# A change to a kernel

A Trainium2 kernel in raw Bass. Each change is traced through the code before it is run; then its result is given, and at the end why.

## The inputs

From the reference program:

~~~python
kernel_name = 'mk_lm_tower_d1_tok_ids512_r4_daef56'
~~~

The reference program's inputs, by name, type and shape:

~~~text
x: int32 [16, 256]
fside_BS_position: float32 [16, 256]
L0_tok_embeddings: float32 [3072, 128]
L0_tok_centers: float32 [3072]
L0_tok_log_variances: float32 [3072]
L0_attn_W_DQ: float32 [128, 64]
L0_attn_W_UQ: float32 [64, 256]
L0_attn_W_QR: float32 [64, 256]
L0_attn_W_DKV: float32 [128, 128]
L0_attn_W_UK: float32 [128, 64]
L0_attn_W_UV: float32 [128, 128]
L0_attn_W_KR: float32 [128, 64]
L0_attn_W_VR: float32 [128, 512]
L0_attn_W_O: float32 [512, 128]
L0_attn_q_ln_w: float32 [64]
L0_attn_kv_ln_w: float32 [128]
L0_attn_q_head_norm_w: float32 [64]
L0_attn_k_head_norm_w: float32 [64]
L0_ffn_w1: float32 [64, 128, 256]
L0_ffn_b1: float32 [64, 256]
L0_ffn_w2: float32 [64, 256, 128]
L0_ffn_b2: float32 [64, 128]
L0_ffn_router_w: float32 [128, 64]
L0_ffn_router_b: float32 [64]
~~~

## The kernel

This version passes the check below. Parts that the changes do not touch are left out, as marked.

~~~python
from contextlib import ExitStack
import numpy as np
import concourse.bass as bass
from concourse import mybir
F32 = mybir.dt.float32
F32R = mybir.dt.float32r
I32 = mybir.dt.int32
ACT = mybir.ActivationFunctionType
ALU = mybir.AluOpType
AX = mybir.AxisListType
P = 128
BATCH, SEQ, DIM = 16, 256, 128
TOKENS = BATCH * SEQ
TILES = TOKENS // P
# ... lines 15 to 18 left out
HEADS, KV, HD, DN, DR = 8, 2, 64, 32, 32
GROUP = HEADS // KV
LQ, LKV = 64, 128
EXPERTS, HIDDEN, ACTIVE = 64, 256, 42
# ... lines 23 to 27 left out
GT = 512
GROUPS = 4
SWEEP_TOKENS = GROUPS * GT
SWEEPS = TOKENS // SWEEP_TOKENS
WRING = 4
# ... lines 33 to 37 left out
SPILL = BLOCKS * SLOTS
ROWS = SPILL + TOKENS
QUAD = 4
# ... lines 41 to 45 left out
NH = HEADS + KV
def after(eng, sem, value):
    if not isinstance(value, int) or value > 0:
        eng.wait_ge(sem, value)
# ... lines 50 to 60 left out
    def link(instruction):
        mark(instruction)
        settle()
# ... lines 64 to 72 left out
def in_range(t, n):
    return not isinstance(t, int) or 0 <= t < n
def lm_tower(nc, tok, pos, emb, centers, logvar, w_dq, w_uq, w_qr, w_dkv, w_uk, w_uv, w_kr, w_vr, w_o,
# ... lines 76 to 78 left out
    mixed_rows = nc.dram_tensor("mixed_rows", [SPILL, DIM], F32, kind="Internal").ap()
    with ExitStack() as whole:
        scattered = whole.enter_context(nc.semaphore("scattered"))
        rows_back = [whole.enter_context(nc.semaphore(f"rows_back{q}")) for q in range(TILES // QUAD)]
        def keep(name, shape, dt=F32):
            return whole.enter_context(nc.sbuf_tensor(name, shape, dt))
        h = keep("h", [P, TILES, DIM])
        ident = keep("ident", [P, P])
        ones_row = keep("ones_row", [1, P])
        mv = keep("mv", [P, TILES, 2])
        rstd = keep("rstd", [P, TILES])
        ones = keep("ones", [P, P])
        with ExitStack() as attention:
# ... lines 92 to 108 left out
            causal = part("causal", [P, P])
            wsum = part("wsum", [P, TILES])
            rsum = part("rsum", [P, TILES])
            source = part("source", [P, TILES], I32)
            mixed = part("mixed", [P, HRING, QUAD, DIM])
            stored = [attention.enter_context(nc.semaphore(f"mixed_stored{k}")) for k in range(HRING)]
            w_loaded = attention.enter_context(nc.semaphore("w_loaded"))
# ... lines 116 to 126 left out
            with ExitStack() as mid:
                qk = mid.enter_context(nc.sbuf_tensor("qk", [P, TILES, NH, HD], F32))
                v_all = mid.enter_context(nc.sbuf_tensor("v_all", [P, TILES, KV * HD], F32))
                rms = mid.enter_context(nc.sbuf_tensor("rms", [P, TILES, NH], F32))
                qkn = mid.enter_context(nc.sbuf_tensor("qkn", [P, 2, NH, HD], F32))
                v_s = mid.enter_context(nc.sbuf_tensor("v_s", [P, 2, 2, KV * HD], F32))
                q_t = mid.enter_context(nc.sbuf_tensor("q_t", [P, 2, GROUP, P], F32))
                k_t = mid.enter_context(nc.sbuf_tensor("k_t", [P, 2, SEQ], F32))
                neg_max = mid.enter_context(nc.sbuf_tensor("neg_max", [P, 4, HEADS], F32))
# ... lines 136 to 148 stand in the diff
            comb_t = last.enter_context(nc.sbuf_tensor("comb_t", [EXPERTS, TOKENS], F32))
            f = expert_buffers(nc, last)
            loader = ExpertLoads(f, comb_rows, w1, b1, w2, b2_rev)
            b1_t = last.enter_context(nc.sbuf_tensor("b1_t", [P, HIDDEN // P, EXPERTS], F32))
            act_out = last.enter_context(nc.sbuf_tensor("act_out", [P, 2, HIDDEN // P, GT], F32))
            scaled = last.enter_context(nc.sbuf_tensor("scaled", [P, WRING, HIDDEN // P, GT], F32))
            block = last.enter_context(nc.Block(name="route_experts"))
# ... lines 156 to 158 left out
def load_attention(sp, w, loaded, w_dq, w_uq, w_qr, w_dkv, w_uk, w_uv, w_kr, w_vr, w_o, q_ln, kv_ln, q_hn, k_hn,
                   rope_cos, rope_sin):
    def load(to, source):
        sp.dma_start(to, source).then_inc(loaded, 16)
        issued.append(to)
    issued = []
    half = DR // 2
# ... lines 166 to 185 left out
    for c in range(2):
        at = slice(c * half, (c + 1) * half)
# ... lines 188 to 190 left out
def embed_buffers(nc, ctx):
    def sb(name, shape):
        return ctx.enter_context(nc.sbuf_tensor(name, shape, F32))
# ... lines 194 to 198 left out
def embed_by_block(nc, tok, pos, centers, logvar, emb, e, ident, ones, ones_row, causal, npos, wsum, rsum, source, flag,
                   by_slot, mixed, mixed_rows, stored, scattered, load_weights):
    QUADS = TILES // QUAD
    LOADS = SLOT_TILES // QUAD
    table = e["table"]
    with ExitStack() as ctx:
        def sb(name, shape, dt=F32):
            return ctx.enter_context(nc.sbuf_tensor("b_" + name, shape, dt))
        def sem(name):
            handle = ctx.enter_context(nc.semaphore("b_" + name))
            numbers.append(handle.num)
            return handle
# ... lines 211 to 234 left out
        slot = sb("slot", [P, TILES])
        dest = sb("dest", [P, TILES], I32)
        square = sb("square", [P, 2, QUAD, P])
# ... lines 238 to 273 left out
        squared = sem("squared")
# ... lines 275 to 289 left out
        block = ctx.enter_context(nc.Block(name="by_block"))
# ... lines 291 to 294 left out
        def _(sp):
# ... lines 296 to 302 left out
            sp.dma_start(by_slot[0:SPILL, :].rearrange("(s p) d -> p s d", p=P),
                         zeros[:].unsqueeze(1).broadcast_to([P, SLOT_TILES, P])).then_inc(cleared, 16)
# ... lines 305 to 310 left out
            for i in range(LOADS):
                at = slice(i * QUAD * P, (i + 1) * QUAD * P)
                sp.dma_start(gauss_s[:, i * QUAD:(i + 1) * QUAD, :],
                             by_slot[at, :].rearrange("(s p) d -> p s d", p=P)).then_inc(slots_in[i], 16)
# ... lines 315 to 321 left out
        def _(pool):
            pool.memset(ident[:], 0.0).then_inc(consts, 1)
# ... lines 324 to 489 left out
        def _(pe):
# ... lines 491 to 493 left out
            pe.transpose(ps_a[:, TILES:2 * TILES], abs_rows[:], ident[0:TILES, 0:TILES]).then_inc(pos_turned, 1)
            def gather(q):
                pe.wait_ge(found_block, q + 1)
                if q >= 2:
                    pe.wait_ge(z_ready, q - 1)
                for k in range(QUAD):
                    t = q * QUAD + k
                    last = pe.matmul(of_tile(q, k), is_block[:, t * P:(t + 1) * P],
                                     blocks[:].rearrange("b a j -> b (a j)"), start=True, stop=True)
                last.then_inc(gathered, 1)
# ... lines 504 to 539 left out
def embed_general(nc, e, h, ident, npos, wsum_out, rsum_out, source, mixed_rows, stored, flag_of, spent):
    RING = 4
    PC = CHUNKS // PARTS
    cent, neg_prec, table = (e[k] for k in ("cent", "neg_prec", "table"))
    with ExitStack() as ctx:
        def sb(name, shape, dt=F32):
            return ctx.enter_context(nc.sbuf_tensor("g_" + name, shape, dt))
        def sem(name):
            return ctx.enter_context(nc.semaphore("g_" + name))
# ... lines 549 to 559 left out
        squared = sem("squared")
# ... lines 561 to 570 left out
        block = ctx.enter_context(nc.Block(name="g_embed"))
# ... lines 572 to 577 left out
        def _(act):
            def square(t, r):
                if in_range(t, TILES):
                    after(act, chosen, t - (RING - 1))
                    act.activation(z[:, r, :], cent[:], ACT.Square, bias=npos[:, bass.ds(t, 1)]).then_inc(squared, 1)
# ... lines 583 to 596 left out
            def body(act):
# ... lines 598 to 602 left out
                act.dma_start(mixed_rows[0:TOKENS, :].rearrange("(t p) d -> p t d", p=P), h[:]).then_inc(rows_out, 16)
# ... lines 604 to 606 left out
        def _(pool):
            def step(t, r):
                pool.wait_ge(squared, t + 1)
# ... lines 610 to 652 left out
        def _(pe):
            def turn(t, r, k):
                if in_range(t, TILES):
                    pe.wait_ge(chosen, t + 1)
                    after(pe, copied, (t - 1) * PARTS + (k + 1))
                    for c in range(PC):
                        at = (k * PC + c) * P
# ... lines 660 to 672 left out
                    turn(t, r, k)
                    multiply(t - 1, (r - 1) % 2, k)
            def body(pe):
                repeat(pe, step, TILES, RING)
# ... lines 677 to 683 stand in the diff
    half = DR // 2
    K_NOPE, V_AT = slice(0, KV * DN), slice(KV * DN, KV * (DN + HD))
    W_RES = slice(C_KR, C_COLS)
    RES_COLS = C_COLS - C_KR
    KR_AT, RES_AT = slice(0, KV * DR), slice(KV * DR, RES_COLS)
    KV_COLS = KV * (DN + HD)
    SS_KV, SS_Q = 2 * P, 2 * P + QUAD
    with ExitStack() as ctx:
        def sb(name, shape, dt=F32):
            return ctx.enter_context(nc.sbuf_tensor("p_" + name, shape, dt))
        def sem(name):
            return signals.enter_context(nc.semaphore("p_" + name))
# ... lines 696 to 715 left out
        turned_cos = sb("turned_cos", [P, 2, NH, DR])
        turned_sin = sb("turned_sin", [P, 2, NH, DR])
        sq = sb("sq", [P, 4, NH, HD])
        hs = sb("hs", [P, 2, QUAD, NH])
# ... lines 720 to 743 left out
        roped = sem("roped")
        squared = sem("squared")
        head_sums = sem("head_sums")
        hs_ready = sem("hs_ready")
# ... lines 748 to 762 stand in the diff
                dve.wait_ge(head_sums, (q + 1) * QUAD)
                dve.scalar_tensor_tensor(out=hs[:, b, :, 0:HEADS], in0=hs[:, b, :, 0:HEADS], scalar=1.0 / HD,
                                         in1=eps_q[:, b].unsqueeze(2).broadcast_to([P, QUAD, HEADS]),
                                         op0=ALU.mult, op1=ALU.add)
                dve.tensor_scalar(hs[:, b, :, HEADS:NH], hs[:, b, :, HEADS:NH], 1.0 / HD, RMS_EPS, ALU.mult,
                                  ALU.add).then_inc(hs_ready, 1)
        def head_rms(dve, q):
            if in_range(q, QUADS):
                dve.wait_ge(h_rooted, q + 1)
                dve.reciprocal(rms[:, q * QUAD:(q + 1) * QUAD, :], h_root[:]).then_inc(rms_ready, 1)
        @block.gpsimd
# ... lines 774 to 800 stand in the diff
                if in_range(q, QUADS):
                    act.wait_ge(var_ready, q + 1)
                    act.activation(x_root[:, q % 2], var_eps[:, q % 2], ACT.Sqrt).then_inc(x_rooted, 1)
            def norm_x(q):
                if in_range(q, QUADS):
                    act.wait_ge(ln_ready, q + 1)
                    after(act, x_turned, q)
                    for k in range(QUAD):
                        last = act.activation(xn[:, k, :], h[:, q * QUAD + k, :], ACT.Identity,
                                              scale=rstd[:, q % 2, k:k + 1], bias=shift[:, q % 2, k:k + 1])
                    last.then_inc(x_normed, 1)
            def copy_x(q):
                if in_range(q, QUADS):
                    act.wait_ge(x_turned, q + 1)
                    act.activation(x_t[:, q % 2], ps_xkv[:], ACT.Copy).then_inc(x_copied, 1)
# ... lines 816 to 823 left out
            def root_kv(q):
                if in_range(q, QUADS):
                    act.wait_ge(kv_mean_ready, q + 1)
                    act.activation(kv_root[:], kv_mean[:], ACT.Sqrt).then_inc(kv_rooted, 1)
            def copy_tile(n):
                if in_range(n, TILES):
# ... lines 830 to 836 left out
                    act.activation(qk[:, t, HEADS:NH, 0:DN], k_nope, ACT.Copy, scale=rms_of)
                    act.activation(qk[:, t, HEADS:NH, DN:HD], k_rope, ACT.Copy)
                    act.activation(v_all[:, t, :], ps_rkv[:, b, RES_COLS:RES_COLS + KV_COLS][:, V_AT], ACT.Copy,
                                   scale=rms_of).then_inc(tile_copied, 1)
            act.activation(warm[:], wsum[:, 0:1], ACT.Sqrt)
            root_x(0)
# ... lines 843 to 860 stand in the diff
            def statistics(q):
                if in_range(q, QUADS):
                    b, at = q % 2, slice(q * QUAD, (q + 1) * QUAD)
                    dve.wait_ge(rows_back[q], 16 * QUAD)
                    for k in range(QUAD):
                        last = dve.bn_stats(stats[:, k, :], h[:, q * QUAD + k, :])
                    link(last)
                    for k in range(QUAD):
                        last = dve.bn_aggr(mean_var[:, b, k, :], stats[:, k, :])
                    link(last)
                    dve.tensor_tensor(var_eps[:, b], mean_var[:, b, :, 1], eps_w[:, at], ALU.add
                                      ).then_inc(var_ready, 1)
            def deviations(q):
                if in_range(q, QUADS):
                    b = q % 2
                    dve.wait_ge(x_rooted, q + 1)
                    link(dve.reciprocal(rstd[:, b], x_root[:, b]))
                    dve.scalar_tensor_tensor(out=shift[:, b], in0=mean_var[:, b, :, 0], scalar=-1.0, in1=rstd[:, b],
                                             op0=ALU.mult, op1=ALU.mult).then_inc(ln_ready, 1)
            def latent_means(q):
                if in_range(q, QUADS):
                    after(dve, hs_ready, q - 1)
                    dve.wait_ge(ss_ready, q + 1)
                    dve.tensor_scalar(eps_q[:, q % 2], ps_cqs[:, SS_Q:SS_Q + QUAD], RMS_EPS / LQ, RMS_EPS * RMS_EPS,
                                      ALU.mult, ALU.add)
                    dve.tensor_scalar(kv_mean[:], ps_cqs[:, SS_KV:SS_KV + QUAD], 1.0 / LKV, RMS_EPS, ALU.mult, ALU.add
                                      ).then_inc(kv_mean_ready, 1)
            def latent_rms(q):
# ... lines 889 to 910 stand in the diff
                for g in range(2):
                    mark(dve.memset(halves[g * LQ:(g + 1) * LQ, k:k + 1], float(g == k)))
            dve.wait_ge(w_loaded, 16 * LOADS_OF_ATTENTION)
            dve.tensor_scalar(w["q"][:], w["q_in"][:], w["qln"][:, 0:1], None, ALU.mult)
            dve.tensor_scalar(w["kv"][:], w["kv_in"][:], w["kvln"][:, 0:1], None, ALU.mult)
            dve.scalar_tensor_tensor(out=w["k_scale"][:], in0=w["hn"][:, 0:1], scalar=float(HD) ** -0.5,
                                     in1=w["hn"][:, 1:2], op0=ALU.mult, op1=ALU.mult)
            dve.wait_ge(vr_turned, 1)
            dve.tensor_copy(vr_t[:].rearrange("p j d -> p (j d)"), ps_q[:, 0, :]).then_inc(vr_copied, 1)
            dve.wait_ge(m_ready, 1)
            dve.tensor_copy(w["latent"][:, C_RES:C_COLS], ps_rkv[:, 0, 0:DIM]).then_inc(w_ready, 1)
            statistics(0)
# ... lines 923 to 944 stand in the diff
            pe.wait_ge(w_loaded, 16 * LOADS_OF_ATTENTION)
            for j in range(GROUP):
                last = pe.transpose(ps_q[:, 0, j * P:(j + 1) * P], w["vr_in"][:, j].rearrange("k g d -> k (g d)"),
                                    ident[:])
# ... lines 949 to 979 left out
            def pair(n):
                if in_range(n, TILES):
# ... lines 982 to 991 left out
                    for m in range(2):
                        k, slot = ORDER[(n + m) % QUAD], (n + m) % SLOTS_OF
                        at = slice(k * P, (k + 1) * P)
# ... lines 995 to 999 left out
            for s in range(QUADS + 1):
                first = (s - 1) * QUAD
                pair(first)
                latents(s)
                pair(first + 2)
                sums(s)
# ... lines 1006 to 1020 stand in the diff
        def sb(name, shape, dt=F32):
            return ctx.enter_context(nc.sbuf_tensor(name, shape, dt))
        def sem(name):
            return signals.enter_context(nc.semaphore(name))
# ... lines 1025 to 1027 left out
        stats = sb("a_stats", [P, 6])
        mv_ring = sb("a_mv_ring", [P, 4, 2])
        warm = sb("a_warm", [P, 1])
        ps_qy = ctx.enter_context(nc.psum_tensor("ps_qy", [P, GROUP, P], F32))
# ... lines 1032 to 1037 stand in the diff
        k_copied = sem("k_copied")
        scored = sem("scored")
        masked = sem("masked")
        max_ready = sem("max_ready")
# ... lines 1042 to 1050 left out
        y_added = sem("y_added")
# ... lines 1052 to 1066 left out
        def _(act):
# ... lines 1068 to 1087 left out
            def copy_mv(u):
                if in_range(u, UNITS):
                    act.wait_ge(mv_ready, u + 4)
                    act.activation(mv[:, bass.ds(u, 4), :], mv_ring[:], ACT.Copy).then_inc(mv_copied, 1)
# ... lines 1092 to 1107 left out
        def _(pool):
            def norm_qk(u, r):
                if in_range(u, UNITS):
                    after(pool, q_turned, u - 1)
                    pool.tensor_tensor(qkn[:, r % 2], qk[:, u], rms[:, bass.ds(u, 1), :]
                                       .rearrange("p a n -> p (a n)").unsqueeze(2).broadcast_to([P, NH, HD]),
                                       ALU.mult).then_inc(qk_normed, 1)
            def copy_v(u, r):
                if in_range(u, UNITS):
                    q, s = r % 2, r // 2 % 2
                    after(pool, mixed, u - 2 - q)
                    pool.tensor_copy(v_s[:, s, q, :], v_all[:, u, :]).then_inc(v_ready, 1)
            def norm_p(u, r):
                if in_range(u, UNITS):
                    keys = (r % 2 + 1) * P
                    pool.wait_ge(rinv_ready, u + 1)
                    pool.tensor_tensor(sm[:, r, :, 0:keys], sm[:, r, :, 0:keys],
                                       rinv[:, r, :].unsqueeze(2).broadcast_to([P, HEADS, keys]), ALU.mult
                                       ).then_inc(p_normed, 1)
            def step(u, r):
# ... lines 1128 to 1133 stand in the diff
            def copy_q(u, r):
                if in_range(u, UNITS):
                    dve.wait_ge(q_turned, u + 1)
                    dve.tensor_copy(q_t[:, r % 2], ps_qy[:]).then_inc(q_copied, 1)
# ... lines 1138 to 1141 left out
            def add_y(u):
                if in_range(u, UNITS):
                    dve.wait_ge(y_ready, u + 1)
                    dve.tensor_tensor(h[:, u, :], h[:, u, :], ps_qy[:, 0, :], ALU.add).then_inc(y_added, 1)
# ... lines 1146 to 1163 left out
            def invert(u, r):
                if in_range(u, UNITS):
                    dve.wait_ge(exp_done, u + 1)
                    dve.reciprocal(rinv[:, r, :], rowsum[:, r, :]).then_inc(rinv_ready, 1)
            def statistics(u, slot):
                if in_range(u, UNITS):
                    hold(dve, y_added, u + 1)
                    if not isinstance(u, int) or u > 0:
                        hold(dve, mv_ready, u)
                    dve.bn_stats(stats[:], h[:, u, :]).then_inc(stats_ready, 1)
                    if slot == 0:
                        after(dve, mv_copied, u // 4)
                    hold(dve, stats_ready, u + 1)
                    dve.bn_aggr(mv_ring[:, slot, :], stats[:]).then_inc(mv_ready, 1)
# ... lines 1178 to 1192 left out
        def _(pe):
# ... lines 1194 to 1216 left out
            def turn_k(u, r):
                if in_range(u, UNITS):
                    pe.wait_ge(qk_normed, u + 1)
# ... lines 1220 to 1223 left out
            def mix(u, r):
                if in_range(u, UNITS):
# ... lines 1226 to 1232 left out
                    for k in range(q + 1):
                        for g in range(KV):
                            at = slice(g * HD, (g + 1) * HD)
# ... lines 1236 to 1239 left out
            def score(u, r):
                if in_range(u, UNITS):
# ... lines 1242 to 1245 left out
                    for n in (n for pair in range(GROUP) for n in (pair, pair + GROUP)):
                        at = slice(n // GROUP * HD, (n // GROUP + 1) * HD)
# ... lines 1248 to 1262 left out
            pe.wait_ge(res_added, TILES)
            all_steps(pe, step)
def route(nc, block, signals, h, ident, ones_row, router_rev, router_b_rev, mv, rstd, x_hi, x_lo, comb_t, comb_rows, f,
          b1_t, loader):
    QT = GT // P
    QUADS = TILES // QT
    HC = HIDDEN // P
    with ExitStack() as ctx:
        def sb(name, shape, dt=F32):
            return ctx.enter_context(nc.sbuf_tensor(name, shape, dt))
        def sem(name):
            return signals.enter_context(nc.semaphore(name))
        rw = sb("rw", [P, EXPERTS])
        rb = sb("rb", [1, EXPERTS])
        shifted = sb("r_shifted", [P, TILES])
        root = sb("r_root", [P, TILES])
        shift = sb("r_shift", [P, TILES])
        warm = sb("r_warm", [P, 1])
        xn = sb("r_xn", [P, 2, QT, DIM])
        x_s = sb("x_s", [P, 2, GT])
        comb = sb("comb", [P, 2, QT, EXPERTS])
        neg_max = sb("r_neg_max", [P, 2, QT])
        e1 = sb("e1", [P, 2, QT, EXPERTS])
        s1 = sb("s1", [P, 2, QT])
        neg_s1 = sb("neg_s1", [P, QT])
        neg_r1 = sb("neg_r1", [P, 2, QT])
        neg_p = sb("neg_p", [P, 2, QT, EXPERTS])
        e2 = sb("e2", [P, 2, QT, EXPERTS])
        left = sb("left", [P, QT, EXPERTS])
        low = sb("low", [P, QT, 8])
        top = sb("top", [P, 2, QT, EXPERTS])
        s2 = sb("s2", [P, QT])
# ... lines 1295 to 1300 stand in the diff
        rooted = sem("r_rooted")
        ln_step = sem("r_ln_step")
        ln_ready = sem("r_ln_ready")
# ... lines 1304 to 1316 left out
        comb_ready = sem("comb_ready")
        comb_turned = sem("comb_turned")
        comb_copied = sem("comb_copied")
# ... lines 1320 to 1333 left out
        def copy_comb(act, q):
            if in_range(q, QUADS):
                act.wait_ge(comb_turned, q + 1)
                act.activation(comb_t[:, cols(q)], ps_c[0:EXPERTS, q % 2], ACT.Copy).then_inc(comb_copied, 1)
# ... lines 1338 to 1345 left out
        def _(sp):
            sp.dma_start(rw[:], router_rev).then_inc(loads, 16)
            sp.dma_start(rb[:], router_b_rev.rearrange("(a n) -> a n", a=1)).then_inc(loads, 16)
            def write_rows(q):
                sp.wait_ge(comb_copied, q + 1)
                sp.dma_start(comb_rows[:, cols(q)], comb_t[:, cols(q)]).then_inc(f["rows_out"], 16)
# ... lines 1352 to 1356 left out
            sp.wait_ge(f["rows_out"], 16 * GROUPS)
# ... lines 1358 to 1362 left out
        def _(act):
# ... lines 1364 to 1374 left out
            def copy_x(q):
                if in_range(q, QUADS):
                    b = q % 2
                    act.wait_ge(turned, q + 1)
                    after(act, x_used, q - 1)
                    act.activation(x_s[:, b], ps_x[:, b], ACT.Copy).then_inc(x_copied, 1)
                    act.activation(x_hi[:, cols(q)], ps_x[:, b], ACT.Copy).then_inc(hi_ready, 1)
# ... lines 1382 to 1422 left out
        def _(dve):
            dve.tensor_scalar(shifted[:], mv[:, :, 1], LN_EPS, None, ALU.add).then_inc(var_eps, 1)
# ... lines 1425 to 1429 left out
            def maximum(q):
                if in_range(q, QUADS):
                    b = q % 2
                    dve.wait_ge(logits, q + 1)
                    dve.tensor_reduce(neg_max[:, b], ps_l[:, b, 0:QT * EXPERTS].rearrange("p (k e) -> p k e", k=QT),
                                      AX.X, ALU.max, negate=True).then_inc(max_ready, 1)
# ... lines 1436 to 1445 left out
            def choose(q):
# ... lines 1447 to 1452 left out
                for n, (taken, op) in enumerate(rounds):
                    source = left if taken else neg_p[:, b]
                    for half, tiles in enumerate(halves):
                        if n:
                            dve.wait_ge(top_step, before + 2 * (n - 1) + half + 1)
# ... lines 1458 to 1521 left out
        def last_turn(pe):
            turn_comb(pe, QUADS - 1)
        return last_weights, last_comb, last_turn, b1_copied, hi_ready, x_used, exp_one, comb_copied
def expert_buffers(nc, ctx):
    def sb(name, shape, dt=F32):
        return ctx.enter_context(nc.sbuf_tensor(name, shape, dt))
    def sem(name):
        return ctx.enter_context(nc.semaphore(name))
    return {
        "w_raw": sb("w_raw", [P, WRING, 2, HIDDEN]),
        "w_hi": sb("w_hi", [P, WRING, 2, HIDDEN], F32R),
# ... lines 1533 to 1535 left out
        "b2_rows": sb("b2_rows", [EXPERTS, DIM]),
        "b1_in": sem("b1_in"),
        "b2_in": sem("b2_in"),
# ... lines 1539 to 1544 left out
class ExpertLoads:
    def __init__(self, f, comb_rows, w1, b1, w2, b2_rev):
        self.f, self.comb_rows, self.w1, self.b1, self.w2, self.b2_rev = f, comb_rows, w1, b1, w2, b2_rev
    def biases(self, sp):
        sp.dma_start(self.f["b1_rows"][:], self.b1).then_inc(self.f["b1_in"], 16)
        sp.dma_start(self.f["b2_rows"][:], self.b2_rev).then_inc(self.f["b2_in"], 16)
# ... lines 1551 to 1555 left out
    def row(self, sp, w, e, r):
        row = self.comb_rows[bass.ds(EXPERTS - 1 - e, 1), bass.ds(w * SWEEP_TOKENS, SWEEP_TOKENS)]
        sp.dma_start(self.f["c_row"][:, r, :], row.broadcast_to([P, SWEEP_TOKENS])).then_inc(self.f["row_in"][r], 16)
def split_weights(pool, f, e, r, loaded, free=None):
    w_raw, w_hi, w_lo = f["w_raw"], f["w_hi"], f["w_lo"]
# ... lines 1561 to 1563 left out
    pool.tensor_copy(w_hi[:, r], w_raw[:, r]).then_inc(f["hi_copied"], 1)
    pool.wait_ge(f["hi_copied"], e + 1)
    pool.tensor_tensor(w_lo[:, r], w_raw[:, r], w_hi[:, r].bitcast(F32), ALU.subtract).then_inc(f["w_split"], 1)
def experts(nc, block, signals, h, ident, x_hi, x_lo, comb_t, f, loader, b1_t, act_out, scaled, routed, out):
    LAG = 4
    RING = LAG
    STEPS = GROUPS * EXPERTS
    BODY = GROUPS * WRING
    ROUNDS = EXPERTS // WRING
    HC = HIDDEN // P
    GTILES = GT // P
    with ExitStack() as ctx:
        def sb(name, shape, dt=F32):
            return ctx.enter_context(nc.sbuf_tensor(name, shape, dt))
        def sem(name):
            return signals.enter_context(nc.semaphore(name))
        w_hi, w_lo, c_row, b2_rows, b2_in, row_in, w_split = (
            f[k] for k in ("w_hi", "w_lo", "c_row", "b2_rows", "b2_in", "row_in", "w_split"))
        s_hi = sb("s_hi", [P, RING, HC, GT], F32R)
# ... lines 1583 to 1586 left out
        ps_y = ctx.enter_context(nc.psum_tensor("f_ps_y", [P, GROUPS, GT], F32))
        hidden = sem("hidden")
        gelu_done = sem("gelu_done")
        scaled_ready = sem("scaled_ready")
        hi_ready = sem("s_hi_ready")
        lo_ready = sem("s_lo_ready")
        summed = sem("summed")
        y_copied = sem("y_copied")
        y_turned = sem("y_turned")
        y_added = sem("f_y_added")
# ... lines 1597 to 1602 stand in the diff
            def load(w, e, r):
                hold(sp, w_split, w * EXPERTS + e - (WRING - 1))
                loader.weights(sp, e, r)
                hold(sp, scaled_ready, (w * EXPERTS + e) * GROUPS - (WRING - 1) * GROUPS)
                loader.row(sp, w, e, r)
            def store(w):
                for g in range(GROUPS):
                    sp.wait_ge(y_added, w * GROUPS + g + 1)
# ... lines 1611 to 1616 left out
            sp.wait_ge(f["rows_out"], 16 * (TOKENS // GT))
# ... lines 1618 to 1623 left out
            sp.wait_ge(stored, 16 * SWEEPS * GROUPS)
# ... lines 1625 to 1636 left out
        def _(act):
# ... lines 1638 to 1643 left out
            def high(S, r, reuse):
                act.wait_ge(scaled_ready, S + 1)
                if reuse:
                    act.wait_ge(summed, S - (LAG - 1))
                act.activation(s_hi[:, r % RING], scaled[:, r % RING], ACT.Copy).then_inc(hi_ready, 1)
            def copy_y(w, g):
                act.wait_ge(summed, w * STEPS + (STEPS - GROUPS + g + 1))
                act.activation(y_t[:, g, :], ps_y[:, g, :], ACT.Copy).then_inc(y_copied, 1)
            act.activation(warm[:], ident[:, 0:1], ACT.Gelu)
            act.wait_ge(b1_copied, 1)
# ... lines 1654 to 1668 stand in the diff
                        high(start + i * BODY + (r - 1), (r - 1) % BODY, True)
            high(SWEEPS * STEPS - 1, BODY - 1, True)
            for g in range(GROUPS):
                copy_y(SWEEPS - 1, g)
        @block.vector
        def _(dve):
            def scale(S, rows_loaded, r, reuse):
# ... lines 1676 to 1678 left out
                if reuse:
                    dve.wait_ge(lo_ready, S - (RING - 1))
                dve.wait_ge(gelu_done, S + 1)
# ... lines 1682 to 1684 left out
            def low(S, r):
                dve.wait_ge(hi_ready, S + 1)
                dve.tensor_tensor(s_lo[:, r % RING], scaled[:, r % RING], s_hi[:, r % RING].bitcast(F32), ALU.subtract
                                  ).then_inc(lo_ready, 1)
            def add_y(w, g):
                dve.wait_ge(y_turned, w * GROUPS + (g + 1))
                tiles = slice(w * (GROUPS * GTILES) + g * GTILES, w * (GROUPS * GTILES) + (g + 1) * GTILES)
                dve.tensor_tensor(h[:, tiles, :], h[:, tiles, :], ps_y[:, g, :].rearrange("p (t d) -> p t d", d=DIM),
                                  ALU.add).then_inc(y_added, 1)
            for w in range(SWEEPS):
# ... lines 1695 to 1705 stand in the diff
                        low(start + i * BODY + (r - 1), (r - 1) % BODY)
            low(SWEEPS * STEPS - 1, BODY - 1)
            for g in range(GROUPS):
                add_y(SWEEPS - 1, g)
        @block.tensor
        def _(pe):
            def tokens(w, g):
                return slice(w * SWEEP_TOKENS + g * GT, w * SWEEP_TOKENS + (g + 1) * GT)
            def first(S, e, w, r, reuse):
# ... lines 1715 to 1717 left out
                if reuse:
                    pe.wait_ge(gelu_done, S - 1)
                for c in range(HC):
                    at = slice(c * P, (c + 1) * P)
                    to = ps_h[:, r % 2, c, :]
                    pe.matmul(to, w_hi[:, k, 0, at], x_hi[:, tokens(w, g)], start=True, stop=False)
# ... lines 1724 to 1741 stand in the diff
                    last = pe.transpose(ps_y[:, g, t * P:(t + 1) * P], y_t[:, g, t * P:(t + 1) * P], ident[:])
                last.then_inc(y_turned, 1)
# ... lines 1744 to 1776 stand in the diff
def kernel(**inputs):
    import concourse.bacc as _bacc
    from concourse.bass_utils import run_bass_kernel_spmd as _run
    half = DR // 2
    inv_freq = 1.0 / 500000.0 ** (np.arange(0, DR, 2, dtype=np.float32) / DR)
    freqs = np.outer(np.arange(SEQ, dtype=np.float32), inv_freq)
    cos, sin = np.cos(freqs).astype(np.float32), np.sin(freqs).astype(np.float32)
# ... lines 1784 to 1811 left out
~~~

## The check

Each version is built for the chip and then run in the instruction-level simulator with its race detector on. The run must end, and the outputs must be finite and agree with the reference within bounds. A version can fail by a data race, a semaphore race, a deadlock, NaN or inf, wrong values, a read of memory that it has not written, or a refusal by the build. The simulator fills memory that was never written with NaN and refuses most reads of bytes that still belong to an earlier tile. The race detector takes semaphore waits and drains, with what follows from them, as order. Queue order serves between TensorE's matmuls and transposes, except in the row-tile case below; on another engine it does not order a compute instruction's write after an earlier compute instruction's read, whatever the distance. It also counts as data races, when nothing orders them, two engines on one PSUM bank and 32-partition quadrant, reads included; two matmuls from different row tiles of one tiling mode into one bank and quadrant; and two Pool instructions in which different Q7 cores both read or both write the same 16 partitions, the cores being counted from each operand's start partition. A wait on an engine's compute instruction covers its earlier compute instructions. Most reads of SBUF or PSUM bytes last written under another tensor's name are refused, padding included.

## Change 1, to the kernel above

~~~diff
--- before.py
+++ after.py
@@ -136,13 +136,12 @@
                 rowsum = mid.enter_context(nc.sbuf_tensor("rowsum", [P, 4, HEADS], F32))
                 rinv = mid.enter_context(nc.sbuf_tensor("rinv", [P, 4, HEADS], F32))
                 rms_ready = mid.enter_context(nc.semaphore("rms_ready"))
-                qk_normed = mid.enter_context(nc.semaphore("qk_normed"))
                 res_added = mid.enter_context(nc.semaphore("res_added"))
                 block = mid.enter_context(nc.Block(name="front_attend"))
                 last_heads = front(nc, block, mid, h, ident, ones, w, w_loaded, wsum, rsum, source, mixed_rows, stored, rows_back,
-                                   qk, v_all, rms, rms_ready, res_added, qkn, qk_normed)
-                attend(nc, block, mid, h, ident, causal, w["out"], w["k_scale"], qk, v_all, rms, res_added, qkn, v_s, q_t,
-                       k_t, neg_max, rowsum, rinv, qk_normed, mv, *last_heads)
+                                   qk, v_all, rms, rms_ready, res_added)
+                attend(nc, block, mid, h, ident, causal, w["out"], w["k_scale"], qk, v_all, rms, rms_ready, res_added,
+                       qkn, v_s, q_t, k_t, neg_max, rowsum, rinv, mv, *last_heads)
         with ExitStack() as last:
             x_hi = last.enter_context(nc.sbuf_tensor("x_hi", [P, TOKENS], F32R))
             x_lo = last.enter_context(nc.sbuf_tensor("x_lo", [P, TOKENS], F32R))
@@ -677,7 +676,7 @@
                 step(TILES, 0)
             engine_program(pe, "pe", body)
 def front(nc, block, signals, h, ident, ones, w, w_loaded, wsum, rsum, source, mixed_rows, stored, rows_back, qk, v_all,
-          rms, rms_ready, res_added, qkn, qk_normed):
+          rms, rms_ready, res_added):
     QUADS = TILES // QUAD
     ORDER = (0, 2, 1, 3)
     SLOTS_OF = 3
@@ -748,15 +747,25 @@
         h_rooted = sem("h_rooted")
         def tile_of(n):
             return n // QUAD * QUAD + ORDER[n % QUAD]
+        def both(n):
+            first = tile_of(n)
+            return slice(first, first + 3, 2)
+        def both_in_quad(n):
+            return slice(ORDER[n % QUAD], ORDER[n % QUAD] + 3, 2)
+        def square(act, n):
+            if in_range(n, TILES):
+                act.wait_ge(roped, n + 2)
+                after(act, head_sums, n - 2)
+                act.activation(sq[:, n % 4:n % 4 + 2], qk[:, both(n)], ACT.Square).then_inc(squared, 2)
         def root_heads(act, q):
             if in_range(q, QUADS):
                 act.wait_ge(hs_ready, q + 1)
                 act.activation(h_root[:], hs[:, q % 2], ACT.Sqrt).then_inc(h_rooted, 1)
         def sum_up(dve, n):
             if in_range(n, TILES):
-                dve.wait_ge(squared, n + 1)
-                dve.tensor_reduce(hs[:, n // QUAD % 2, ORDER[n % QUAD], :], sq[:, n % 4], AX.X, ALU.add
-                                  ).then_inc(head_sums, 1)
+                dve.wait_ge(squared, n + 2)
+                dve.tensor_reduce(hs[:, n // QUAD % 2, both_in_quad(n), :], sq[:, n % 4:n % 4 + 2], AX.X, ALU.add
+                                  ).then_inc(head_sums, 2)
         def head_means(dve, q):
             if in_range(q, QUADS):
                 b = q % 2
@@ -774,27 +783,10 @@
         def _(pool):
             for k in range(HRING):
                 pool.wait_ge(stored[k], 16 * STORES_OF)
-            def gather(q):
-                if in_range(q, QUADS):
-                    for t in range(q * QUAD, (q + 1) * QUAD):
-                        pool.indirect_dma_start(h[:, t, :], None, mixed_rows,
-                                                bass.IndirectOffsetOnAxis(ap=source[:, t:t + 1], axis=0)
-                                                ).then_inc(rows_back[q], 16)
-            def square(n):
-                pool.wait_ge(roped, n + 1)
-                after(pool, head_sums, n - 3)
-                pool.tensor_tensor(sq[:, n % 4], qk[:, tile_of(n)], qk[:, tile_of(n)], ALU.mult).then_inc(squared, 1)
-            for q in range(3):
-                gather(q)
-            for q in range(QUADS):
-                gather(q + 3)
-                if q == QUADS - 1:
-                    pool.wait_ge(rms_ready, 1)
-                    for u in range(2):
-                        pool.tensor_tensor(qkn[:, u], qk[:, u], rms[:, u, :].unsqueeze(2).broadcast_to([P, NH, HD]),
-                                           ALU.mult).then_inc(qk_normed, 1)
-                for n in range(q * QUAD, (q + 1) * QUAD):
-                    square(n)
+            for t in range(TILES):
+                pool.indirect_dma_start(h[:, t, :], None, mixed_rows,
+                                        bass.IndirectOffsetOnAxis(ap=source[:, t:t + 1], axis=0)
+                                        ).then_inc(rows_back[t // QUAD], 16)
         @block.scalar
         def _(act):
             def root_x(q):
@@ -843,18 +835,22 @@
             norm_x(0)
             copy_x(0)
             root_x(1)
+            norm_x(1)
             for s in range(QUADS + 1):
                 first = (s - 1) * QUAD
-                norm_x(s + 1)
+                square(act, first - 2)
                 copy_tile(first)
                 copy_tile(first + 1)
+                root_heads(act, s - 2)
                 copy_c(s)
                 copy_tile(first + 2)
                 copy_tile(first + 3)
+                square(act, first)
+                copy_x(s + 1)
+                root_kv(s)
                 root_x(s + 2)
-                root_kv(s)
-                copy_x(s + 1)
-                root_heads(act, s - 2)
+                norm_x(s + 2)
+            square(act, TILES - 2)
         @block.vector
         def _(dve):
             mark, settle, link = chain(dve, dve_step, 0)
@@ -889,22 +885,26 @@
                 if in_range(q, QUADS):
                     dve.wait_ge(kv_rooted, q + 1)
                     dve.reciprocal(kv_rms[:, q % 2], kv_root[:]).then_inc(kv_ready, 1)
-            def rotate(n):
+            def residual(n):
                 if in_range(n, TILES):
-                    t, b = tile_of(n), n % 2
-                    x = qk[:, t, :, DN:HD]
-                    cos = w["cos"][:, t % 2:t % 2 + 1, :].broadcast_to([P, NH, DR])
-                    sin = w["sin"][:, t % 2:t % 2 + 1, :].broadcast_to([P, NH, DR])
+                    t = tile_of(n)
                     dve.wait_ge(tile_copied, n + 1)
                     dve.scalar_tensor_tensor(out=h[:, t, :], in0=h[:, t, :], scalar=rsum[:, t:t + 1],
                                              in1=ps_rkv[:, n % SLOTS_OF, RES_AT], op0=ALU.mult, op1=ALU.add
                                              ).then_inc(res_added, 1)
-                    dve.tensor_tensor(turned_sin[:, b, :, 0:half], qk[:, t, :, DN + half:HD], sin[:, :, 0:half],
+            def rotate(n):
+                if in_range(n, TILES):
+                    parity = tile_of(n) % 2
+                    pair = qk[:, both(n)]
+                    cos = w["cos"][:, parity:parity + 1, :].unsqueeze(1).broadcast_to([P, 2, NH, DR])
+                    sin = w["sin"][:, parity:parity + 1, :].unsqueeze(1).broadcast_to([P, 2, NH, DR])
+                    after(dve, roped, n)
+                    dve.tensor_tensor(turned_sin[:, :, :, 0:half], pair[:, :, :, DN + half:HD], sin[:, :, :, 0:half],
                                       ALU.mult)
-                    dve.tensor_tensor(turned_sin[:, b, :, half:DR], qk[:, t, :, DN:DN + half], sin[:, :, half:DR],
+                    dve.tensor_tensor(turned_sin[:, :, :, half:DR], pair[:, :, :, DN:DN + half], sin[:, :, :, half:DR],
                                       ALU.mult)
-                    link(dve.tensor_tensor(turned_cos[:, b], x, cos, ALU.mult))
-                    dve.tensor_tensor(x, turned_cos[:, b], turned_sin[:, b], ALU.add).then_inc(roped, 1)
+                    link(dve.tensor_tensor(turned_cos[:], pair[:, :, :, DN:HD], cos, ALU.mult))
+                    dve.tensor_tensor(pair[:, :, :, DN:HD], turned_cos[:], turned_sin[:], ALU.add).then_inc(roped, 2)
             link(dve.scalar_tensor_tensor(out=eps_w[:], in0=wsum[:], scalar=LN_EPS, in1=wsum[:], op0=ALU.mult,
                                           op1=ALU.mult))
             for k in range(2):
@@ -923,22 +923,27 @@
             deviations(0)
             statistics(1)
             deviations(1)
-            for s in range(QUADS + 1):
+            latent_means(0)
+            latent_rms(0)
+            statistics(2)
+            deviations(2)
+            for s in range(1, QUADS + 1):
                 first = (s - 1) * QUAD
+                sum_up(dve, first - 4)
+                sum_up(dve, first - 2)
+                head_means(dve, s - 2)
+                residual(first)
+                residual(first + 1)
                 rotate(first)
-                rotate(first + 1)
                 statistics(s + 2)
-                sum_up(dve, first - 2)
+                head_rms(dve, s - 2)
+                residual(first + 2)
+                residual(first + 3)
+                latent_means(s)
                 rotate(first + 2)
-                rotate(first + 3)
+                latent_rms(s)
                 deviations(s + 2)
-                sum_up(dve, first - 1)
-                head_means(dve, s - 2)
-                sum_up(dve, first)
-                latent_means(s)
-                latent_rms(s)
-                sum_up(dve, first + 1)
-                head_rms(dve, s - 2)
+            sum_up(dve, TILES - 4)
             settle()
         @block.tensor
         def _(pe):
@@ -1006,15 +1011,14 @@
                 turn_x(s + 1)
         def last_head_sums(dve):
             sum_up(dve, TILES - 2)
-            sum_up(dve, TILES - 1)
             head_means(dve, QUADS - 1)
         def last_head_roots(act):
             root_heads(act, QUADS - 1)
         def last_head_rms(dve):
             head_rms(dve, QUADS - 1)
         return last_head_sums, last_head_roots, last_head_rms
-def attend(nc, block, signals, h, ident, causal, w_out, k_scale, qk, v_all, rms, res_added, qkn, v_s, q_t, k_t, neg_max,
-           rowsum, rinv, qk_normed, mv, last_head_sums, last_head_roots, last_head_rms):
+def attend(nc, block, signals, h, ident, causal, w_out, k_scale, qk, v_all, rms, rms_ready, res_added, qkn, v_s, q_t,
+           k_t, neg_max, rowsum, rinv, mv, last_head_sums, last_head_roots, last_head_rms):
     UNITS = 2 * BATCH
     FIRST_EXPS = 5
     with ExitStack() as ctx:
@@ -1032,6 +1036,7 @@
         ps_ko = ctx.enter_context(nc.psum_tensor("ps_ko", [P, GROUP, P], F32))
         ps_s = ctx.enter_context(nc.psum_tensor("ps_s", [P, HEADS, SEQ], F32))
         ps_p = ctx.enter_context(nc.psum_tensor("ps_p", [P, HEADS, P], F32))
+        qk_normed = sem("qk_normed")
         q_turned = sem("q_turned")
         k_turned = sem("k_turned")
         q_copied = sem("q_copied")
@@ -1128,6 +1133,9 @@
                 norm_qk(u + 2, (r + 2) % 4)
                 copy_v(u - 3, (r - 3) % 4)
                 norm_p(u - 3, (r - 3) % 4)
+            pool.wait_ge(rms_ready, 1)
+            norm_qk(0, 0)
+            norm_qk(1, 1)
             all_steps(pool, step)
         @block.vector
         def _(dve):
@@ -1295,6 +1303,7 @@
         r2 = sb("r2", [P, 2, QT])
         ps_x = ctx.enter_context(nc.psum_tensor("r_ps_x", [P, 2, GT], F32))
         ps_l = ctx.enter_context(nc.psum_tensor("ps_l", [P, 2, 512], F32))
+        ctx.enter_context(nc.psum_tensor("r_unused", [P, 2, GT], F32))
         ps_c = ctx.enter_context(nc.psum_tensor("r_ps_c", [P, 2, GT], F32))
         loads = sem("r_loads")
         var_eps = sem("r_var_eps")
@@ -1597,6 +1606,7 @@
         stored = sem("stored")
         last_weights, last_comb, last_turn, b1_copied, hi_copied_x, x_used, exp_one, comb_copied = routed
         QUADS_OF_ROUTE = TOKENS // GT
+        FIRST_OF_COMB = 2
         y_tokens = out.rearrange("b s d -> (b s) d").rearrange("(w t p) d -> w p t d", w=SWEEPS, p=P)
         @block.sync
         def _(sp):
@@ -1654,15 +1664,15 @@
             for w in range(SWEEPS):
                 start = w * STEPS
                 for r in range(BODY):
+                    if w and 1 <= r <= GROUPS:
+                        copy_y(w - 1, r - 1)
                     gelu(start + r, r // GROUPS, r)
                     if w == 0 and r == 1:
                         last_weights(act)
                     if w or r:
                         high(start + (r - 1), (r - 1) % BODY, w > 0 or r - 1 >= LAG)
-                    if w == 0 and r == 1:
+                    if w == 0 and r == 4:
                         last_comb(act)
-                    if w and 1 <= r <= GROUPS:
-                        copy_y(w - 1, r - 1)
                 with act.Fori(1, STEPS // BODY) as i:
                     for r in range(BODY):
                         gelu(start + i * BODY + r, i * WRING + r // GROUPS, r)
@@ -1695,11 +1705,11 @@
                 start = w * STEPS
                 rows = w * (16 * ROUNDS)
                 for r in range(BODY):
+                    if w and 2 <= r < 2 + GROUPS:
+                        add_y(w - 1, r - 2)
                     scale(start + r, rows + 16, r, w > 0 or r >= RING)
                     if w or r:
                         low(start + (r - 1), (r - 1) % BODY)
-                    if w and 2 <= r < 2 + GROUPS:
-                        add_y(w - 1, r - 2)
                 with dve.Fori(1, STEPS // BODY) as i:
                     for r in range(BODY):
                         scale(start + i * BODY + r, rows + i * 16 + 16, r, True)
@@ -1724,18 +1734,19 @@
                     pe.matmul(to, w_hi[:, k, 0, at], x_lo[:, tokens(w, g)], start=False, stop=False)
                     last = pe.matmul(to, w_lo[:, k, 0, at], x_hi[:, tokens(w, g)], start=False, stop=True)
                 last.then_inc(hidden, 1)
-            def second(S, r, last_step):
+            def second(S, r, first_step, last_step):
                 g, k, slot = r % GROUPS, r // GROUPS, r % RING
                 pe.wait_ge(lo_ready, S + 1)
                 for c in range(HC):
                     at = slice(c * P, (c + 1) * P)
-                    pe.matmul(ps_y[:, g, :], w_hi[:, k, 1, at], s_hi[:, slot, c, :], start=False, stop=False)
+                    pe.matmul(ps_y[:, g, :], w_hi[:, k, 1, at], s_hi[:, slot, c, :], start=first_step and c == 0,
+                              stop=False)
                     pe.matmul(ps_y[:, g, :], w_hi[:, k, 1, at], s_lo[:, slot, c, :], start=False, stop=False)
                     last = pe.matmul(ps_y[:, g, :], w_lo[:, k, 1, at], s_hi[:, slot, c, :], start=False,
                                      stop=last_step and c == HC - 1)
                 last.then_inc(summed, 1)
             def bias_y(w, g):
-                pe.matmul(ps_y[:, g, :], b2_rows[:], comb_t[:, tokens(w, g)], start=True, stop=False)
+                pe.matmul(ps_y[:, g, :], b2_rows[:], comb_t[:, tokens(w, g)], start=False, stop=False)
             def turn_y(w, g):
                 pe.wait_ge(y_copied, w * GROUPS + (g + 1))
                 for t in range(GTILES):
@@ -1744,33 +1755,32 @@
             pe.wait_ge(hi_copied_x, QUADS_OF_ROUTE)
             pe.wait_ge(x_used, QUADS_OF_ROUTE)
             pe.wait_ge(exp_one, QUADS_OF_ROUTE)
+            pe.wait_ge(b2_in, 16)
             for w in range(SWEEPS):
                 start = w * STEPS
                 for r in range(BODY):
+                    if LAG <= r < LAG + GROUPS:
+                        after(pe, y_added, (w - 1) * GROUPS + (r - LAG + 1))
+                    if w == 0 and r == LAG + FIRST_OF_COMB:
+                        pe.wait_ge(comb_copied, QUADS_OF_ROUTE)
                     if r >= LAG:
-                        second(start + (r - LAG), r - LAG, False)
+                        second(start + (r - LAG), r - LAG, r - LAG < GROUPS, False)
                     elif w:
-                        second(start - LAG + r, BODY - LAG + r, True)
+                        second(start - LAG + r, BODY - LAG + r, False, True)
                     first(start + r, w * EXPERTS + r // GROUPS, w, r, w > 0 or r >= 2)
-                    if w == 0 and r == 1:
+                    if w == 0 and r == LAG - 1:
                         last_turn(pe)
-                    if w == 0 and r == LAG - 1:
-                        pe.wait_ge(b2_in, 16)
-                        pe.wait_ge(comb_copied, QUADS_OF_ROUTE)
-                        for g in range(GROUPS):
-                            bias_y(w, g)
                     if w and 1 <= r <= GROUPS:
                         turn_y(w - 1, r - 1)
-                    if w and 2 <= r < 2 + GROUPS:
-                        pe.wait_ge(y_added, (w - 1) * GROUPS + (r - 1))
-                        bias_y(w, r - 2)
+                    if r >= BODY - GROUPS:
+                        bias_y(w, r - (BODY - GROUPS))
                 with pe.Fori(1, STEPS // BODY) as i:
                     for r in range(BODY):
                         at = start + i * BODY
-                        second(at + (r - LAG), (r - LAG) % BODY, False)
+                        second(at + (r - LAG), (r - LAG) % BODY, False, False)
                         first(at + r, w * EXPERTS + i * WRING + r // GROUPS, w, r, True)
             for r in range(LAG):
-                second(SWEEPS * STEPS - LAG + r, BODY - LAG + r, True)
+                second(SWEEPS * STEPS - LAG + r, BODY - LAG + r, False, True)
             for g in range(GROUPS):
                 turn_y(SWEEPS - 1, g)
 _OUTS = [((BATCH, SEQ, DIM), "float32")]
~~~

### Trace

1. Hunks in diff order.
 - `qk_normed` leaves the caller; `rms_ready` is passed to `attend`.
 - `front` loses `qkn, qk_normed`.
 - Squares move from Pool to ACT in pairs. `sum_up` is paired, with increments of 2 on `squared` and `head_sums`.
 - Pool in front now only issues the 32 gathers.
 - The ACT order in front changes.
 - `rotate` splits into `residual` and a paired `rotate`, incrementing `roped` by 2.
 - The DVE order in front changes.
 - `last_head_sums` keeps one `sum_up`.
 - `attend` allocates `qk_normed`; Pool does `norm_qk(0)` and `norm_qk(1)` there.
 - `r_unused` adds two PSUM banks in route.
 - In experts, `copy_y`/`add_y` move ahead, `last_comb` and `last_turn` move later, `second` opens the group, and `bias_y` joins late.

2. Pair indices. `ORDER` is (0,2,1,3). n=0 gives `slice(0,3,2)`, tiles 0 and 2. n=2 gives 1 and 3. n=30 gives `slice(29,32,2)`, tiles 29 and 31, inside 32. Both tiles share a parity, so one cos row serves. `qk[:, both(n)]` is [P,2,10,64]; the rotated slices are [P,2,10,16], three free dims. The Trainium skill describes tensor_tensor as three 3-D patterns, with partitions carried apart, so this fits. The reduce output `hs[..., both_in_quad(n), :]` is [P,2,10] against an input of [P,2,10,64]. Shapes agree.

3. Is an increment of 2 legal on compute? The Trainium skill says compute semaphores go by 1, yet names no refusal; the kernel notes say they can be 1. No printed line settles it, so it stays a small risk. The counts: `rotate(n)` brings `roped` to n+2, as `square` waits. `square(n)` brings `squared` to n+2, as `sum_up` waits.

4. Ring `sq`: pair n uses slots n%4 and n%4+1, last read by pair n-4, whose `sum_up` brings `head_sums` to n-2. `after(act, head_sums, n - 2)` matches. For n=30 it needs 28, given by `sum_up(26)` at s=8. ACT issues 0, then 2,4, ..., 26,28, and 30 after the loop. DVE takes 24 and 26 at s=8, 28 after the loop, and 30 in `last_head_sums`; total 32 for `head_means(7)`.

5. Does `square` read settled `qk`? `residual(n)` and `residual(n+1)` wait `tile_copied` up to n+2 before `rotate(n)`, whose last op signals `roped`. Both ACT copies and the DVE add are covered.

6. `turned_cos`/`turned_sin` are now shared by every pair. `after(dve, roped, n)` waits for the previous final add, their last reader. Inside, `link` on the cosine product settles the earlier two as well, before the in-place add.

7. Single buffers after reordering.
 - `kv_mean`: `latent_means(s)` comes after `latent_rms(s-1)`, which waited on `kv_rooted`.
 - `kv_root`: ACT waits `kv_mean_ready` q+1, issued after the earlier reciprocal.
 - `eps_q[q%2]`: `hs_ready` q-1 is given by `head_means(s-2)`, earlier in the same trip.
 - `hs[b]`: `head_rms(q-2)` waited `h_rooted` at s=q, and `sum_up(4q)` runs at s=q+2.
 - `rstd[b]`: `root_x(q)` follows `norm_x(q-2)` on ACT.
 - `mean_var[b]`: the `link` after `bn_stats` covers the old `shift` op.
 - `kv_rms[b]`: `residual` at s-1 already waited for all copies of quad s-2.

8. Deadlock in front? At s=0, ACT has done `norm_x(1)`, so PE can run `turn_x(1)` and release `copy_x(1)`; then `root_kv(0)` releases DVE's `latent_rms(0)`, then `statistics(2)`, `root_x(2)`, `deviations(2)`, `norm_x(2)`. At s=3 (first=8), ACT: `square(6)` needs `roped` 8, from s=2. `root_heads(1)` needs `head_means(1)`, which needs `squared` 8, just supplied. `square(8)` needs `rotate(8)`, preceded by `residual(9)`, whose copy ACT issued before. `norm_x(5)` needs `deviations(5)`, behind `latent_rms(3)`, freed by `root_kv(3)` ahead of it. At s=8 the out-of-range calls drop out. PE waits in `pair`, `latents` and `sums` are partly left out; the dependencies traced from printed signals do not cycle.

9. Pool in attend: `pool.wait_ge(rms_ready, 1)` covers quad 0's rotation and rms. Literal u=0 and 1 give `after` values -1 and 0, no waits. `norm_qk(3)` waits `q_turned` 2, and PE passed `res_added` 32 first; the last `residual(31)` is issued after `head_rms(6)`, so rms quads 0 to 6 are covered. Quad 7 is needed at u=28, with `q_turned` 27, far behind the DVE's `last_head_rms` and copies. The counts of `qk_normed` are unchanged if `all_steps` starts at 0, as the old pre-normalising implied. The gathers had no compute dependency except queue position; each `rows_back[q]` gets 64.

10. PSUM in route: `ps_x` banks 0-1, `ps_l` 2-3, `r_unused` 4-5, `ps_c` 6-7: exactly 8. In experts `ps_h` holds 4 banks and `ps_y` comes next, 4-7. So `ps_y[0]` and `ps_y[1]` meet no route reader; `ps_y[2]` and `ps_y[3]` meet `ps_c`. `comb_copied` 8 is waited at r=6, directly before the `second` of g=2.

11. Does that wait hang? `last_turn` on PE is at r=3 after `first(3)`, needing gelu 0 and 1 only. ACT `last_comb` at r=4 follows `gelu(4)` and `high(3)`. `gelu(4)` needs PE `first(4)` after `second(0)`, with `low(0)` from DVE r=1. `high(3)` needs `scale(3)`, still expert 0's row. PE at r=6 finds the copy reachable. Expert 1's weights must arrive without `comb_copied` 8; the SP lines are left out, though SP's `rows_out` wait there is only 16*GROUPS.

12. Accumulation: `second` at r=4..7 uses `start` on c==0, N=512, M=128, clearing the bank. The bias at r=12..15 has `start=False` and enters g=0..3 once per sweep, inside the open groups, after both `comb_copied` and `b2_in`. Bits are set, so it adds. Fori trips pass `first_step=False`, and the stop is on the last four. The sum is the same set of terms.

13. Sweep 1: `copy_y(0,g)` at ACT r=g+1 needs PE `second` at r=g. `turn_y` is at PE r=g+1 after `first`. `add_y` at DVE r=g+2. PE at r=4+g waits `y_added` g+1 before restarting the bank. The tightest case, g=3: PE r=4 does `second(start)` with `low(start)` from DVE r=1, then `turn_y(3)`; DVE r=5 adds; PE r=7 waits 4. No cycle. For w=0 the values are -3 to 0, so nothing is waited.

14. Weighing: no printed fault. Remaining risks are the increment of 2 and the left-out PE and SP waits. The riskiest new access is `second` for g=2 over the old `ps_c` bank, closed by `pe.wait_ge(comb_copied, QUADS_OF_ROUTE)` at r=6. The forecast is that the version should pass.

Verdict before the run: it passes the check (chance of passing: 80 in 100).

### Result

The version failed with a data race.

~~~text
RaceCondition: Single-core race (core 0)
WRITE(s_hi) without proper synchronization with prior op READ(comb) which is PE instruction #1492, but this WRITE is only synchronized with PE instructions through #1491.
Prior Instruction I-7120 :  PE Matmult wait:S[comb_ready]>=8 out=[dt.float32@r_ps_c_set+512:[[1024, 64], [1, 128]]] in=[dt.float32@ident_set:[[128, 128], [1, 128]], dt.float32@comb_set+256:[[512, 128], [1, 64]]] start_tensor_calc=True stop_tensor_calc=True is_transpose=True tile_size=(128, 64) tile_position=(0, 0) 
Current Instruction I-6030 : ACT Activation wait:S[scaled_ready]>=3 out=[dt.float32r@s_hi_set+2048:[[4096, 128], [1, 1024]]] in=[dt.float32@scaled_set+2048:[[4096, 128], [1, 1024]], 0, 1, 0] func=ActivationFunctionType.Copy  update:S[s_hi_ready]++1
~~~

## Trying a fix

PE instruction #1492, a transpose of `comb` in `last_turn`, is not ordered before ACT's write of `s_hi` at element 2048, slot 2, which is `high(2)`. The experts' `s_hi` reuses route's SBUF: summing the printed shapes puts `comb` at about bytes 9100 to 11200, inside slot 2 (8192 to 12288). ACT runs `gelu(3)` before `high(2)`. That gelu likely waits `hidden` 4, signalled by `first(3)`, so PE is known through #1491. The change moved `last_turn` from r == 1 to r == LAG - 1, after `first(3)`. A repair can put the transposes before a signal that `high(2)` already follows. At r == LAG - 2 they precede `first(3)`; slots 0 and 1 miss `comb`. This keeps the turn later than before, without another wait.

~~~diff
--- before.py
+++ after.py
@@ -1769,5 +1769,5 @@
                         second(start - LAG + r, BODY - LAG + r, False, True)
                     first(start + r, w * EXPERTS + r // GROUPS, w, r, w > 0 or r >= 2)
-                    if w == 0 and r == LAG - 1:
+                    if w == 0 and r == LAG - 2:
                         last_turn(pe)
                     if w and 1 <= r <= GROUPS:
~~~

The transposes now stand between `first(2)` and `first(3)`, so `hidden` 4 covers them before `high(2)` writes. The wait on `comb_ready` 8 was reachable after `first(1)` in the passing kernel, so it should be reachable here. No count or space changes, and `last_comb` still follows. The remaining risk is another route buffer under `s_lo` slot 1, whose order may have rested on the turn at r == 1, or a separate fault later in the experts. Chance of passing: 85 in 100.

The patched version passed the check.

The pass confirms that `last_turn` after `first(2)` is ordered before `high(2)`, and that no second fault was hidden in the simulator; the patched version was not run on a chip. That `gelu(3)` waits `hidden` 4 rests on a left-out line. The try first marks it "likely", and its forecast then states it as certain. The patch cures the fault and gives up one trip of the turn's delay. Running `last_comb(act)` before `high(2)` would likely serve too (not run).

## Why change 1 failed

The rule that decides the case, which the check's text and the message both bear out, is that a wait covers an engine only through the signalling instruction and what came before it. A PE instruction placed directly after that signal is not covered by that wait, however close it stands.

Before the change `last_turn` stood after `first(1)`, ahead of `first(2)` and `first(3)`. The chain from `first(2)`'s result through `gelu_done` and `scaled_ready` therefore already covered it when `high(2)` wrote.

The bytes are truly shared, and the Trainium skill's architecture page calls unsynchronised access to one memory a real hazard. A chip may read overwritten `comb`.

The trace in hindsight. Step 11 went wrong. It placed "`last_turn` on PE is at r=3 after `first(3)`" and asked only "Does that wait hang?". That its operand `comb` would still be intact was assumed. Step 10 mapped the route-to-experts reuse for PSUM and did not do the same for SBUF, where `route`'s `sb` tensors and `experts`' `s_hi` reuse one region in the same way.

The printed code was nearly enough: `gelu`'s own wait is left out, but it has to cover `first(S)`, whose result `gelu(S)` reads. The tensors from `rw` to `comb` are all listed with shapes, `s_hi` is `[P, RING, HC, GT]` with 4,096 bytes a slot, and `high(S)` for the first steps runs in ACT trip S+1. Listing what orders the moved transposes before `high(2)` gives nothing after `first(3)`.

Step 3's doubt over `.then_inc(roped, 2)` can be closed for the simulator: the patched version keeps it and passes. That settles nothing about a chip. Step 14 ranked the PSUM reuse as riskiest and so missed the moved SBUF read.

To carry over. When a compute instruction that reads a closed scope's buffer is moved later among the next scope's work, lay out both scopes' SBUF bytes and check that each new writer of those bytes is ordered, directly or through other waits, behind a signal given by the moved read or by a later compute instruction or drain of its engine.
